# Move the node-table build into the pass loop, keep the matmul array busy with filler matmuls, and reorder the prologue loads

A Trainium2 kernel in raw Bass, reviewed for correctness before it was run.

## The reference

~~~python
import numpy as np
import jax
import jax.numpy as jnp
def _softmax(x, axis=-1):
    return jax.nn.softmax(x, axis=axis)
def _gelu(x):
    return jax.nn.gelu(x, approximate=True)
def _silu(x):
    return jax.nn.silu(x)
def _sigmoid(x):
    return jax.nn.sigmoid(x)
def _layernorm(x, axis=-1, eps=1e-05):
    m = jnp.mean(x, axis=axis, keepdims=True)
    v = jnp.var(x, axis=axis, keepdims=True)
    return (x - m) / jnp.sqrt(v + eps)
def _scatter_add(tgt, idx, src, axis=0):
    return tgt.at[idx].add(src)
def _segment_sum(src, seg, n):
    return jax.ops.segment_sum(src, seg, n)
kernel_name = 'mk_gnn_resnorm_d1_gnn_r8_2c994b'
def setup_inputs(seed: int=0):
    np.random.seed(seed)
    _w = jnp.asarray
    def _rec_inputs():
        import jax
        import jax.numpy as jnp
        _gk = jax.random.key(seed)
        x = -0.0005121 + 1.001 * jax.random.normal(jax.random.fold_in(_gk, 1), (6250, 64), jnp.float32)
        _s = jax.random.randint(jax.random.fold_in(_gk, 2), (100000,), 0, 6250, jnp.int32)
        _d = jax.random.randint(jax.random.fold_in(_gk, 3), (100000,), 0, 6250, jnp.int32)
        _loop = jnp.arange(6250, dtype=jnp.int32)
        src = jnp.concatenate([_s, _d, _loop])
        dst = jnp.concatenate([_d, _s, _loop])
        _o = jnp.argsort(dst, stable=True)
        src = src[_o]
        dst = dst[_o]
        edge_attr_64 = 0.000189758 + 1.00013 * jax.random.normal(jax.random.fold_in(_gk, 12), (206250, 64), jnp.float32)
        return (x, src, dst, edge_attr_64)
    x, src, dst, edge_attr_64 = _rec_inputs()
    def _L0_gnn_setup():
        import jax, jax.numpy as jnp
        import numpy as np
        N_NODES = 6250
        N_EDGES = 100000
        IN_NODE = 64
        IN_EDGE = 64
        HIDDEN = 128
        OUT_NODE = 64
        def _linear_params(key, fan_in, fan_out):
            k1, k2 = jax.random.split(key)
            bound = 1.0 / np.sqrt(fan_in)
            W = jax.random.uniform(k1, (fan_out, fan_in), jnp.float32, -bound, bound)
            b = jax.random.uniform(k2, (fan_out,), jnp.float32, -bound, bound)
            return (W, b)
        key = jax.random.key(seed)
        ks = jax.random.split(key, 10)
        src_node_features = jax.random.normal(ks[0], (N_NODES, IN_NODE), jnp.float32)
        edge_index = jax.random.randint(ks[1], (2, N_EDGES), 0, N_NODES, dtype=jnp.int32).astype(jnp.int64)
        edge_attr = jax.random.normal(ks[2], (N_EDGES, IN_EDGE), jnp.float32)
        u = jax.random.normal(ks[3], (1, 16), jnp.float32)
        batch = jnp.zeros((N_NODES,), jnp.int64)
        W1a, b1a = _linear_params(ks[4], IN_NODE + IN_EDGE, HIDDEN)
        W1b, b1b = _linear_params(ks[5], HIDDEN, OUT_NODE)
        W2a, b2a = _linear_params(ks[6], IN_NODE + OUT_NODE, HIDDEN)
        W2b, b2b = _linear_params(ks[7], HIDDEN, OUT_NODE)
        Wr, br = _linear_params(ks[8], OUT_NODE + IN_NODE, OUT_NODE)
        return {'src_node_features': src_node_features, 'edge_index': edge_index, 'edge_attr': edge_attr, 'u': u, 'batch': batch, 'W1a': W1a, 'b1a': b1a, 'W1b': W1b, 'b1b': b1b, 'W2a': W2a, 'b2a': b2a, 'W2b': W2b, 'b2b': b2b, 'Wr': Wr, 'br': br}
    _L0_gnn_all = _L0_gnn_setup()
    _L0_gnn_in = {k: v for k, v in _L0_gnn_all.items() if k in ('u', 'W1a', 'b1a', 'W1b', 'b1b', 'W2a', 'b2a', 'W2b', 'b2b', 'Wr', 'br')}
    del _L0_gnn_all
    return {'x': x, 'src': src, 'dst': dst, 'edge_attr_64': edge_attr_64, 'L0_gnn_u': _L0_gnn_in['u'], 'L0_gnn_W1a': _L0_gnn_in['W1a'], 'L0_gnn_b1a': _L0_gnn_in['b1a'], 'L0_gnn_W1b': _L0_gnn_in['W1b'], 'L0_gnn_b1b': _L0_gnn_in['b1b'], 'L0_gnn_W2a': _L0_gnn_in['W2a'], 'L0_gnn_b2a': _L0_gnn_in['b2a'], 'L0_gnn_W2b': _L0_gnn_in['W2b'], 'L0_gnn_b2b': _L0_gnn_in['b2b'], 'L0_gnn_Wr': _L0_gnn_in['Wr'], 'L0_gnn_br': _L0_gnn_in['br']}
def reference(x, src, dst, edge_attr_64, L0_gnn_u, L0_gnn_W1a, L0_gnn_b1a, L0_gnn_W1b, L0_gnn_b1b, L0_gnn_W2a, L0_gnn_b2a, L0_gnn_W2b, L0_gnn_b2b, L0_gnn_Wr, L0_gnn_br):
    import jax
    import jax.numpy as jnp
    def _L0_gnn_ref(src_node_features, edge_index, edge_attr, u, batch, W1a, b1a, W1b, b1b, W2a, b2a, W2b, b2b, Wr, br):
        import jax, jax.numpy as jnp
        import numpy as np
        N_NODES = 6250
        N_EDGES = 100000
        IN_NODE = 64
        IN_EDGE = 64
        HIDDEN = 128
        OUT_NODE = 64
        def _linear_params(key, fan_in, fan_out):
            k1, k2 = jax.random.split(key)
            bound = 1.0 / np.sqrt(fan_in)
            W = jax.random.uniform(k1, (fan_out, fan_in), jnp.float32, -bound, bound)
            b = jax.random.uniform(k2, (fan_out,), jnp.float32, -bound, bound)
            return (W, b)
        n_nodes = src_node_features.shape[0]
        row, col = (edge_index[0], edge_index[1])
        msg = jnp.concatenate([src_node_features[col], edge_attr], axis=1)
        h = jax.nn.relu(msg @ W1a.T + b1a)
        h = h @ W1b.T + b1b
        sums = jax.ops.segment_sum(h, row, num_segments=n_nodes)
        counts = jax.ops.segment_sum(jnp.ones((h.shape[0],), h.dtype), row, num_segments=n_nodes)
        agg = sums / jnp.maximum(counts, 1.0)[:, None]
        z = jnp.concatenate([src_node_features, agg], axis=1)
        z = jax.nn.relu(z @ W2a.T + b2a)
        z = z @ W2b.T + b2b
        out = jnp.concatenate([z, src_node_features], axis=1) @ Wr.T + br
        return out
    edge_index = jnp.stack([src, dst])
    batch0 = jnp.zeros((6250,), jnp.int32)
    x = _layernorm(x + _L0_gnn_ref(x, edge_index, edge_attr_64, L0_gnn_u, batch0, L0_gnn_W1a, L0_gnn_b1a, L0_gnn_W1b, L0_gnn_b1b, L0_gnn_W2a, L0_gnn_b2a, L0_gnn_W2b, L0_gnn_b2b, L0_gnn_Wr, L0_gnn_br), axis=-1)
    return x
_drawn_inputs = setup_inputs
def setup_inputs(seed=0):
    import zlib
    import numpy as np
    out = dict(_drawn_inputs(seed))
    spreads = {}
    factors = {'edge_attr_64': 8.0,
     'L0_gnn_W1a': 8.0,
     'L0_gnn_b1a': 30.821,
     'L0_gnn_W1b': 8.0,
     'L0_gnn_b1b': 58.172,
     'L0_gnn_b2a': 28.271,
     'L0_gnn_b2b': 11.011,
     'L0_gnn_br': 4.291}
    for name, (base, spread) in spreads.items():
        noise = np.random.default_rng([zlib.crc32(name.encode()), seed]).standard_normal(out[name].shape)
        drawn = base * np.exp(spread * noise) if base else spread * noise
        out[name] = jnp.asarray(drawn.astype(out[name].dtype))
    for name, factor in factors.items():
        out[name] = (out[name] * factor).astype(out[name].dtype)
    return out
~~~

## The kernel before

This version passed the check below.

Parts that the change does not touch are left out, as marked.

~~~python
import numpy as np
import concourse.bass as bass
from concourse import mybir
from contextlib import ExitStack
N = 6250
E = 206250
D = 64
H = 128
GE = 512
NQ = 403
NT = 4 * NQ
NBK = 13
BQ = 31
BG = 2 * BQ
NC = 49
CL = NC + 1
R = 3
KC = 120
PART = 65
ROW = R * 3 * PART + 1
RUN = 14
CAP = 128 * RUN
MARGIN = 8 * RUN
OVER = 86
STRIDE = CAP + 2 * MARGIN
ZROW = NC * STRIDE // RUN
TRASH = (ZROW + 1) * RUN
NROT = 16
ROWS = -(-(TRASH + NROT * 128) // RUN) * RUN
NX = NC * 128
WIN = 64
PB = 13
LEAD = 44
FIRST = -LEAD // 2
OCN = 42
NB = 3
CQ = 2
PARTS = 5
LINKS = 12
COPIES = 2
NP = -(-NQ // 2)
NDC = -(-NQ // 4)
NS = 8
TABLES = BQ * (NBK - 1) - 2
TAILS = TABLES + 4
BIG = 1024.0
MAGIC = 12582912.0
EPS = 1e-5
TW = 65
# ... lines 50 to 53 left out
TR = RUN // 2
TP = 2 * NC
HALF = RUN * R // 2
def program(nc, xt, dstr, srcc, dstc, ea, wpk, cst, pos3, out):
    f32, bf16, i32, i16 = mybir.dt.float32, mybir.dt.bfloat16, mybir.dt.int32, mybir.dt.int16
    ALU, ACT, AX = mybir.AluOpType, mybir.ActivationFunctionType, mybir.AxisListType
    region = nc.dram_tensor("region", [ROWS, ROW // 2], i32, kind="Internal").ap()
    runs = region.rearrange("(r k) f -> r (k f)", k=RUN)
    ptab = nc.dram_tensor("ptab", [NX, H], f32, kind="Internal").ap()
    keyd = nc.dram_tensor("keyd", [NQ, GE], bf16, kind="Internal").ap()
    ctx = ExitStack()
    with ctx:
        def sb(name, shape, dt=f32):
            return ctx.enter_context(nc.sbuf_tensor(name, shape, dt))
        def pb(name, n):
            return ctx.enter_context(nc.psum_tensor(name, [128, n], f32))
        def sem(name):
            return ctx.enter_context(nc.semaphore(name))
        W = sb("W", [128, W_ALL])
        C = sb("C", [128, C_ALL])
# ... lines 74 to 86 left out
        WRX = sb("WRX", [65, D])
        G = sb("G", [64, D])
# ... lines 89 to 106 left out
        OC = sb("OC", [128, OCN, 4, CL], bf16)
# ... lines 108 to 118 left out
        BS = sb("BS", [128, 2, 2, 2, CL], bf16)
        Dz = sb("Dz", [128, 2, 3, BG])
        S = sb("S", [128, 4, 2, 128], bf16)
# ... lines 122 to 138 left out
        Z = sb("Z", [128, 2, 3, 8, PART])
        Zb = Z[:, :, :, :, :].bitcast(bf16)
        Dzb = Dz[:, :, :, :].bitcast(bf16)
        M = sb("M", [128, 2, 4, R, 128], bf16)
# ... lines 143 to 148 left out
        OH = sb("OH", [128, 2, RUN, R, 128], bf16)
        T = sb("T", [128, NC + 1, TW])
# ... lines 151 to 155 left out
        ZT = eab[:, 1, :].rearrange("p (s f) -> p s f", s=2)
# ... lines 157 to 166 left out
        pzg = gbuf[:, 2, 0:3 * 512].rearrange("p (s f) -> p s f", s=3)
        def pz(n):
            return pzo[:, n, :] if n < 10 else pzg[:, n - 10, :]
        gw = gbuf[:, :, :].bitcast(i32)
        zero = gw[:, 2, 2048:2048 + ROW // 2]
        HH = pb("HH", 512)
        MS = pb("MS", 512)
        CK = pb("CK", 512)
        PA = pb("PA", 1024)
        PBk = pb("PBk", 1024)
        RK = pb("RK", 512)
        Q_OFT, Q_OFI, Q_OFF, Q_DEST, Q_MORE = 200, 300, 400, 464, 490
        def col(c, p=128):
            return C[0:p, c:c + 1]
        def rowsof(b):
            return 128 if b < 3 else NQ - 384
        def quads_of(c):
            return min(CQ, NQ - CQ * c)
        def bank4(n):
            return (PA, PBk)[n // 2 % 2][:, 512 * (n % 2):512 * (n % 2) + 512]
        (p_c, p_w, p_sc, p_f, p_g, p_v, p_k, p_t, p_s, p_P, p_pz, p_pt) = [sem(f"p{i}") for i in range(12)]
        p_xt = [sem(f"p_xt{k}") for k in range(4)]
        p_di = [sem(f"p_di{b}") for b in range(4)]
        def ptiles(n):
            return min(4, NC - 4 * n)
        with nc.Block() as block:
            @block.sync
            def _(e):
                e.dma_start(C[:, :], cst).then_inc(p_c, 16)
                for b in range(4):
                    n = rowsof(b)
                    e.dma_start(di[0:n, b, :], dstr[128 * b:128 * b + n, :]).then_inc(p_di[b], 16)
                e.dma_start(dc[:, :], dstc).then_inc(p_sc, 16)
                e.dma_start(sc[:, :], srcc).then_inc(p_sc, 16)
                for n in range(PB):
                    t = ptiles(n)
                    e.wait_ge(p_pz, n + 1)
                    e.dma_start(ptab[512 * n:512 * n + 128 * t, :].rearrange("(t p) f -> p t f", p=128),
                                pz(n)[:, 0:128 * t].rearrange("p (t h) -> p t h", h=H)).then_inc(p_pt, 16)
            @block.scalar
            def _(e):
                e.dma_start(W[:, :], wpk).then_inc(p_w, 16)
                for k in range(4):
                    e.dma_start(xta[:, 1664 * k:min(NX, 1664 * k + 1664)],
                                xt[:, 1664 * k:min(NX, 1664 * k + 1664)]).then_inc(p_xt[k], 16)
                e.dma_start(pos_of[:, :, :], pos3).then_inc(p_k, 16)
                e.wait_ge(p_c, 16)
                e.activation(scrap[:, :], col(C_EPS), ACT.Sqrt)
                def fold(k, o, i):
                    e.wait_ge(p_f, k)
                    e.activation(o, i, ACT.Copy).then_inc(p_g, 1)
                fold(1, WRX[0:64, :], HH[0:64, 0:D])
                fold(2, G[:, :], MS[0:64, 0:D])
                for n in range(PB):
                    w = 128 * ptiles(n)
                    e.wait_ge(p_P, n + 1)
                    e.activation(pz(n)[:, 0:w], bank4(n)[:, 0:w], ACT.Copy).then_inc(p_pz, 1)
                fold(4, Wc[:, :], HH[:, 0:D])
                fold(5, WRX[64:65, :], MS[64:65, 0:D])
                e.wait_ge(p_k, 16)
            @block.gpsimd
            def _(e):
                e.memset(Z[:, :, :, :, :], 0.0).then_inc(p_t, 1)
                e.memset(T[:, :, :], 0.0)
                e.memset(stg[:, :, :], 0.0)
                e.memset(oneg[:, :], 1.0)
# ... lines 233 to 236 left out
                e.memset(BS[:, :, :, :, :], 0.0)
                e.memset(ind[:, :], 0.0).then_inc(p_t, 1)
                e.wait_ge(p_t, 2)
                e.memset(ind[:, 62:63], 1.0)
                e.memset(Z[:, :, 1, :, 64:65], 1.0).then_inc(p_t, 1)
            @block.vector
            def _(e):
                turn = [0]
                def then(ins):
                    turn[0] += 1
                    ins.then_inc(p_v, 1)
                    e.wait_ge(p_v, turn[0])
                e.memset(span[:, :], 0.0)
                then(e.memset(base[:, :], 0.0))
                e.memset(oneb[:, :], 1.0)
                e.memset(cntS[32:64, 1::2, :], 0.0)
                e.memset(cntS[32:64, 0::2, :], 1.0)
                e.wait_ge(p_c, 16)
                e.tensor_copy(trib[:, :], C[:, C_TRI:C_TRI + 128])
                e.tensor_copy(tri50[:, :], C[0:CL, C_TRI50:C_TRI50 + CL])
                e.tensor_copy(sel[:, :], C[:, C_SEL:C_SEL + BQ])
                e.tensor_copy(rotb[:, :], C[0:1, C_ROT:C_ROT + BG])
                e.tensor_copy(carry[:, :], C[0:CL, C_NEVER:C_NEVER + 1])
                e.tensor_tensor(tri51[:, :], C[0:CL, C_TRI50:C_TRI50 + CL], C[0:CL, C_ID:C_ID + CL], ALU.add)
                e.tensor_copy(clsb[:, :], C[:, C_CLS:C_CLS + CL])
                e.tensor_copy(iotab[:, :], C[0:CL, C_IOTA:C_IOTA + KC])
                e.tensor_copy(laneb[:, :], C[:, C_LANE:C_LANE + 128])
                for b in range(4):
                    n = rowsof(b)
                    e.wait_ge(p_di[b], 16)
                    e.tensor_reduce(base[0:n, b:b + 1], di[0:n, b, :], AX.X, ALU.min)
                    then(e.tensor_reduce(big[0:n, b:b + 1], di[0:n, b, :], AX.X, ALU.max))
                    e.tensor_tensor(span[0:n, b:b + 1], big[0:n, b:b + 1], base[0:n, b:b + 1], ALU.subtract)
                e.wait_ge(p_w, 16)
                e.tensor_copy(pw[0:64, :, :], W[0:64, None, W_E:W_E + H].to_broadcast([64, 4, H]))
                then(e.memset(spi[:, 0:1], 0))
                e.tensor_reduce(span[:, 4:5], span[:, 0:4], AX.X, ALU.max).then_inc(p_s, 1)
                e.wait_ge(p_f, 3)
                then(e.tensor_reduce(spm[:, 0:1], RK[0:1, 0:128], AX.X, ALU.max))
                then(e.tensor_scalar(spi[0:1, 1:2], spm[:, 0:1], 0.0, None, ALU.max))
                then(e.tensor_scalar(spi[0:1, 2:3], spi[0:1, 1:2], 0x7FC0, None, ALU.bitwise_and))
                e.wait_ge(p_t, 3)
                then(e.tensor_scalar(state[0:1, 0:1], spi[0:1, 2:3], 1.0 / 64, 1.0, ALU.mult, ALU.add))
                then(e.memset(trip[:, :], 1))
            @block.tensor
            def _(e):
                mid = C[0:64, C_MID:C_MID + D]
                e.wait_ge(p_c, 16)
                e.wait_ge(p_w, 16)
                e.matmul(HH[:, 0:D], W[0:64, W_RX:W_RX + 2 * D], mid, start=True, stop=False)
                e.matmul(HH[:, 0:D], C[0:64, C_ID2:C_ID2 + 2 * D], mid, start=False, stop=True).then_inc(p_f, 1)
                e.matmul(MS[0:64, 0:D], W[0:64, W_RZ:W_RZ + D], mid, start=True, stop=True).then_inc(p_f, 1)
                for n in range(PB):
                    for k in range(min(4, (512 * n + 511) // 1664 + 1)):
                        e.wait_ge(p_xt[k], 16)
                    if n >= 4:
                        e.wait_ge(p_pz, n - 3)
                    for t in range(ptiles(n)):
                        last = e.matmul(bank4(n)[:, 128 * t:128 * t + 128],
                                        xta[:, 512 * n + 128 * t:512 * n + 128 * t + 128],
                                        W[0:65, W_XA:W_XA + H], start=True, stop=True)
                    last.then_inc(p_P, 1)
                    if n == 8:
                        e.wait_ge(p_s, 1)
                        e.matmul(RK[0:1, 0:128], span[:, 4:5], ident, start=True, stop=True).then_inc(p_f, 1)
                e.wait_ge(p_g, 2)
                e.matmul(HH[:, 0:D], W[0:64, W_2B:W_2B + H], G[:, :], start=True, stop=True).then_inc(p_f, 1)
                e.matmul(MS[64:65, 0:D], W[0:64, W_B2B:W_B2B + 1], G[:, :], start=True, stop=False)
                e.matmul(MS[64:65, 0:D], W[0:64, W_BR:W_BR + 1], mid, start=False, stop=True).then_inc(p_f, 1)
        trips = nc.alloc_registers("trips", engines=mybir.ALL_ENGINES)
        nc.regs_mov(trips, 1)
# ... lines 308 to 312 left out
        s_nx = [sem(f"s_nx{i}") for i in range(2)]
        s_ob = [sem(f"s_ob{i}") for i in range(3)]
        s_xo = [sem(f"s_xo{i}") for i in range(2)]
        (s_key, s_dg, s_bb, s_bc, s_zz,
         s_idx, s_oc, s_rk, s_ch1, s_cc, s_S, s_dst, s_tab, s_tail,
         s_oh, s_h, s_relu, s_msg, s_x, s_r, s_l, s_M, s_pA, s_pB, s_eA, s_eB,
         s_OHv, s_acc, s_ad, s_nt, s_tx, s_zt, s_z1, s_r1, s_y, s_sq, s_var, s_rt, s_fin, s_sw, s_zr, s_zs, s_id) = [
            sem(f"s{i}") for i in range(43)]
        again = [*s_ch, *s_pw, *s_sc, *s_gb, *s_kw, *s_nx, *s_ob, *s_xo,
                 s_key, s_dg, s_bb, s_bc, s_zz,
                 s_idx, s_oc, s_rk, s_ch1, s_cc, s_S, s_dst, s_tab, s_tail,
                 s_oh, s_h, s_relu, s_msg, s_x, s_r, s_l, s_M, s_pA, s_pB, s_eA, s_eB,
                 s_OHv, s_acc, s_ad, s_nt, s_tx, s_zt, s_z1, s_r1, s_y, s_sq, s_var, s_rt, s_fin, s_sw, s_zr, s_zs, s_id]
        TURNS = range(FIRST, NP + 2)
        def block_at(i, lag):
            return (i + lag) // BQ if (i + lag) % BQ == 0 and 0 <= (i + lag) // BQ < NBK else None
        def pe_ranks(i):
            return (0 <= i + 42 < NQ or 0 <= i + 5 < NQ or 0 <= i + 4 < NQ or block_at(i, 11) is not None
                    or block_at(i, 10) is not None or block_at(i, 7) is not None or i in (TABLES + 1, TABLES + 2))
# ... lines 332 to 341 left out
        NPAIR = (NC + 1) // 2
        NBAT = -(-NC // 4)
# ... lines 344 to 347 left out
        with nc.Fori(0, trips) as _k:
            with nc.Block() as block:
                @block.sync
                def _(e):
# ... lines 352 to 365 left out
                    def load_window(q):
                        w = e.value_load(wb[q % 128:q % 128 + 1, q // 128:q // 128 + 1], min_val=0, max_val=NX - WIN)
                        if q >= 4:
                            e.wait_ge(s_h, q - 3)
                        e.dma_start(pw[64:128, q % 4, :], ptab[bass.ds(w, WIN), :]).then_inc(s_pw[q % 4], 16)
                    for c in range(NB):
                        load_chunk(c)
                    e.wait_ge(p_pt, 16 * PB)
                    for c in range(NP):
                        if c >= NB:
                            load_chunk(c)
                        for q in range(CQ * c, CQ * c + quads_of(c)):
                            load_window(q)
                        if c == 40:
                            e.wait_ge(s_zz, 1)
                            e.dma_start(region[ZROW * RUN:ZROW * RUN + RUN, :], zero[0:RUN, :]).then_inc(s_zr, 16)
                    def load_x(n):
                        if n >= 2:
                            e.wait_ge(s_y, n - 1)
                        w = 128 * in_batch(n)
                        e.dma_start(ZT[64:128, n % 2, 0:w], xt[0:64, 512 * n:512 * n + w]).then_inc(s_nx[n % 2], 16)
                        e.dma_start(xo[:, n % 2, 0:w], xt[:, 512 * n:512 * n + w]).then_inc(s_xo[n % 2], 16)
                    e.wait_ge(s_h, NQ)
                    load_x(0)
                    load_x(1)
                    for n in range(NBAT):
                        k = in_batch(n)
                        if n + 2 < NBAT:
                            load_x(n + 2)
                        e.wait_ge(s_fin, n + 1)
                        if n < NBAT - 1:
                            e.dma_start(out[512 * n:512 * n + 512, :].rearrange("(c p) f -> p c f", p=128),
# ... lines 398 to 403 left out
                def _(e):
                    for b in range(4):
                        e.wait_ge(s_dg, b + 1)
                        n = rowsof(b)
                        e.matmul(RK[:, 128 * b:128 * b + n], C[0:n, C_ONES:C_ONES + 128], diag[0:n, b, 0:n],
                                 start=True, stop=True).then_inc(s_bb, 1)
                    def hidden(q):
                        c = q // CQ
# ... lines 412 to 417 left out
                        e.matmul(HH[:, :], pw[:, q % 4, :], eab[:, c % NB, at_q:at_q + GE],
                                 start=True, stop=True).then_inc(s_h, 1)
                    def message(q, j):
                        if j == 0:
# ... lines 422 to 429 left out
                    def permute(q, h, beside=None):
                        P = (PA, PBk)[h]
                        if h == 0:
                            e.wait_ge(s_l, q // 2 + 1)
                            e.wait_ge(s_M, q + 1)
                        if q >= 1:
                            e.wait_ge((s_eA, s_eB)[h], q)
                        for j in range(R):
                            for t in range(2):
                                last = e.matmul(P[:, 256 * j:256 * j + 3 * PART].rearrange("p (k f) -> p k f", k=3),
                                                M[:, q % 2, 2 * h + t, j, :],
                                                Zb[:, q // 2 % 2, :, 4 * (q % 2) + 2 * h + t, 1::2],
                                                start=t == 0, stop=t == 1)
                                if (j, t) == (R - 1, 1):
                                    last.then_inc((s_pA, s_pB)[h], 1)
                                if beside is not None and (j, t) in ((0, 1), (2, 0)):
                                    message(beside, 2 * h + j // 2)
                    def rank(i, beside=None):
# ... lines 448 to 535 left out
                                            C[0:NC, C_ID:C_ID + NC], start=True, stop=True)
                        if i == TABLES + 2:
                            e.wait_ge(s_tab, 8)
                            last = e.matmul(RK[:, Q_MORE:Q_MORE + 1], C[0:1, C_ONES:C_ONES + 128], state[0:1, 2:3],
                                            start=True, stop=True)
                        last.then_inc(s_rk, 1)
                    e.wait_ge(s_bc, 1)
                    for m in TURNS:
                        if 0 <= 2 * m < NQ:
                            hidden(2 * m)
                        if 0 <= 2 * m - 3 < NQ:
                            permute(2 * m - 3, 0)
                            permute(2 * m - 3, 1)
                        if 0 <= 2 * m + 1 < NQ:
                            hidden(2 * m + 1)
                        rank(2 * m)
                        even = 2 * m if 0 <= 2 * m < NQ else None
                        odd = 2 * m + 1 if 0 <= 2 * m + 1 < NQ else None
                        if 0 <= 2 * m - 2 < NQ:
                            permute(2 * m - 2, 0, even)
                            permute(2 * m - 2, 1, even)
                        elif even is not None:
                            for j in range(4):
                                message(even, j)
                        rank(2 * m + 1, odd)
                    def gather_sum(c):
                        e.wait_ge(s_gb[c % 3], 16 * (c // 3 + 1))
                        if c >= 4 and c % 2 == 0:
                            e.wait_ge(s_ad, 3 * (c // 2 - 1))
                        o = PA[:, 512 * (c // 2 % 2) + 256 * (c % 2):512 * (c // 2 % 2) + 256 * (c % 2) + 3 * PART]
                        for k in range(RUN):
                            if k % TR == 0:
                                e.wait_ge(s_OHv, 2 * c + k // TR + 1)
                            for j in range(R):
                                last = e.matmul(o, OH[:, c % 2, k, j, :],
                                                gb[:, c % 3, ROW * k + 3 * PART * j:ROW * k + 3 * PART * (j + 1)],
                                                start=k == 0 and j == 0, stop=k == RUN - 1 and j == R - 1)
                        last.then_inc(s_acc, 1)
                    def turn(n):
                        e.wait_ge(s_nt, n + 1)
                        if n >= 2:
                            e.wait_ge(s_zt, n - 1)
                        for k in range(in_batch(n)):
                            last = e.transpose(PBk[0:64, 512 * (n % 2) + 128 * k:512 * (n % 2) + 128 * k + 128],
                                               NTb[:, n % 2, k, :], ident)
                        last.then_inc(s_tx, 1)
                    def first(n):
                        e.wait_ge(s_zt, n + 1)
                        e.wait_ge(s_nx[n % 2], 16 * (n // 2 + 1))
                        if n >= 1:
                            e.wait_ge(s_r1, n)
                        w = 128 * in_batch(n)
                        e.matmul(HH[:, 0:w], W[:, W_2O:W_2O + H], ZT[:, n % 2, 0:w],
                                 start=True, stop=True).then_inc(s_z1, 1)
                    def second(n):
                        e.wait_ge(s_r1, n + 1)
                        e.wait_ge(s_xo[n % 2], 16 * (n // 2 + 1))
                        if n >= 2:
                            e.wait_ge(s_fin, n - 1)
                        for k in range(in_batch(n)):
                            o = (MS, RK)[n % 2][:, D * k:D * k + D]
                            p = slice(128 * k, 128 * k + 128)
                            e.matmul(o, z1[:, n % 2, p], Wc[:, :], start=True, stop=False)
                            last = e.matmul(o, xo[:, n % 2, p], WRX[:, :], start=False, stop=True)
                        last.then_inc(s_y, 1)
                    e.wait_ge(s_eA, NQ)
                    e.wait_ge(s_eB, NQ)
# ... lines 603 to 622 left out
                def _(e):
                    def relu(q):
                        e.wait_ge(s_h, q + 1)
                        if q >= 2:
                            e.wait_ge(s_msg, q // 2)
                        e.activation(hT[:, q % 2, :], HH[:, :], ACT.Relu).then_inc(s_relu, 1)
                    def copy_id(m):
                        n = 4 * of_pair(m)
# ... lines 631 to 635 left out
                    def copy_x(m):
                        n = 4 * of_pair(m)
                        e.wait_ge(s_msg, m + 1)
                        e.activation(Z[:, m % 2, 0, 0:n, 0:D],
                                     MS[:, 0:n * D].rearrange("p (j f) -> p j f", f=D), ACT.Copy).then_inc(s_x, 1)
                    def copy_chain(i):
                        b = block_at(i, 12)
                        if b is not None:
                            e.wait_ge(s_rk, pe_count[i])
                            e.activation(cntS[32:32 + BQ, :, :], CK[32:32 + BQ, 0:4 * CL].rearrange(
                                "p (t c) -> p t c", t=4), ACT.Copy).then_inc(s_cc, 1)
                            e.activation(BS[32:32 + BQ, b % 2, :, 1, :], CK[32:32 + BQ, 0:4 * CL].rearrange(
                                "p (g t c) -> p g t c", g=2, t=2)[:, :, 0, :], ACT.Copy).then_inc(s_cc, 1)
                    def evict(q, h):
                        g = 2 * q + h
# ... lines 651 to 654 left out
                            for b in range(4):
                                e.wait_ge(s_kw[b], 16)
                        P = (PA, PBk)[h]
                        e.activation(stb[:, g % NS, 0:9 * PART].rearrange("p (j f) -> p j f", j=R),
                                     P[0:KC, 0:768].rearrange("p (j f) -> p j f", j=R)[:, :, 0:3 * PART],
                                     ACT.Copy).then_inc((s_eA, s_eB)[h], 1)
                    for m in TURNS:
                        if 0 <= 2 * m < NQ:
                            relu(2 * m)
                        copy_chain(2 * m - 1)
                        if 0 <= 2 * m - 3 < NQ:
                            evict(2 * m - 3, 0)
                            evict(2 * m - 3, 1)
# ... lines 668 to 677 left out
                    def copy_zt(n):
                        w = 128 * in_batch(n)
                        e.wait_ge(s_tx, n + 1)
                        if n >= 2:
                            e.wait_ge(s_y, n - 1)
                        e.activation(ZT[0:64, n % 2, 0:w], PBk[0:64, 512 * (n % 2):512 * (n % 2) + w],
                                     ACT.Copy).then_inc(s_zt, 1)
                    def relu2(n):
                        w = 128 * in_batch(n)
                        e.wait_ge(s_z1, n + 1)
                        if n >= 2:
                            e.wait_ge(s_y, n - 1)
                        e.activation(z1[:, n % 2, 0:w], HH[:, 0:w], ACT.Relu,
                                     bias=W[:, W_B2A:W_B2A + 1]).then_inc(s_r1, 1)
                    def square(n):
                        k = in_batch(n)
                        e.wait_ge(s_y, n + 1)
                        if n >= 2:
                            e.wait_ge(s_var, n - 1)
                        e.activation(sq[:, n % 2, 0:k, :], (MS, RK)[n % 2][:, 0:D * k].rearrange("p (k f) -> p k f", f=D),
                                     ACT.Square).then_inc(s_sq, 1)
                    def root(n):
                        k = in_batch(n)
                        e.wait_ge(s_var, n + 1)
                        e.activation(cnt[:, n % 2, 2, 0:k], cnt[:, n % 2, 1, 0:k], ACT.Sqrt, bias=col(C_EPS),
                                     scale=1.0 / D).then_inc(s_rt, 1)
                    def ids(c):
                        e.wait_ge(s_gb[c % 3], 16 * (c // 3 + 1))
                        if c >= 2:
                            e.wait_ge(s_OHv, 2 * (c - 2) + 2)
                        of = gb[:, c % 3, :].rearrange("p (k w) -> p k w", w=ROW)[:, :, 0:9 * PART].rearrange(
                            "p k (j f) -> p k j f", j=R)[:, :, :, D:D + 1]
                        e.activation(ids2[:, c % 2, :, :].rearrange("p (k j) u -> p k j u", j=R),
                                     of.to_broadcast([128, RUN, R, 2]), ACT.Copy).then_inc(s_id, 1)
                    for c in range(NC + 16):
                        if c < NC:
                            ids(c)
                        for after, step in ((8, copy_zt), (9, relu2), (10, square), (12, root)):
                            n = (c - after) // 4
                            if c >= after and (c - after) % 4 == 0 and n < NBAT:
                                step(n)
                @block.vector
                def _(e):
                    links = [0]
                    def link(ins):
                        links[0] += 1
                        ins.then_inc(s_ch1, 1)
                    def after_link():
                        e.wait_ge(s_ch1, links[0])
                    def windows(b):
                        n = rowsof(b)
                        e.tensor_scalar(wb[0:n, b:b + 1], base[0:n, b:b + 1], float(NX - WIN), None, ALU.min)
                        e.tensor_scalar(wf[0:n, b:b + 1], base[0:n, b:b + 1], float(NX - WIN), None, ALU.min).then_inc(s_sw, 1)
                        e.tensor_scalar(diag[0:n, b, 0:n], C[0:n, C_ID:C_ID + n], base[0:n, b:b + 1], None,
                                        ALU.mult).then_inc(s_dg, 1)
                    def keys(b):
                        n = rowsof(b)
                        e.wait_ge(s_sw, b + 1)
                        e.tensor_scalar(keyb[0:n, b, :], di[0:n, b, :], wf[0:n, b:b + 1], None, ALU.subtract).then_inc(s_key, 1)
                    def index(b):
                        n = 4 * BQ
# ... lines 739 to 742 left out
                        e.tensor_tensor(kd[:, :].rearrange("p (q t) -> p q t", t=4), d.rearrange("p (q t) -> p q t", t=4),
                                        baseB[:, BQ * b:BQ * b + BQ, None].to_broadcast([128, BQ, 4]),
                                        ALU.subtract).then_inc(s_idx, 1)
                        e.tensor_scalar(hi[:, :], s, 0x7F80, None, ALU.bitwise_and).then_inc(s_idx, 1)
                        e.wait_ge(s_idx, m + 1)
                        e.tensor_scalar(off_any[:, :], kd[:, :], 0x7FC0, None, ALU.bitwise_and).then_inc(s_idx, 1)
                        e.wait_ge(s_idx, m + 2)
                        e.tensor_tensor(lid[:, n * (b % 4):n * (b % 4) + n], s, hi[:, :], ALU.subtract).then_inc(s_idx, 1)
                        e.wait_ge(s_idx, m + 3)
                        e.scalar_tensor_tensor(cls[:, n * (b % 2):n * (b % 2) + n, :], off_any[:, :, None].to_broadcast([128, n, 2]), float(128 * NC / WIN),
                                               hi[:, :, None].to_broadcast([128, n, 2]), ALU.mult, ALU.max).then_inc(s_idx, 1)
                    def classes(m):
                        q, n = 2 * m, 4 * of_pair(m)
# ... lines 756 to 770 left out
                    def rest(m):
                        n = 4 * of_pair(m)
                        e.wait_ge(s_x, m + 1)
                        e.tensor_tensor(Z[:, m % 2, 1, 0:n, 0:D],
                                        MS[:, 0:n * D].rearrange("p (j f) -> p j f", f=D),
                                        Zb[:, m % 2, 0, 0:n, 1:2 * D:2], ALU.subtract).then_inc(s_r, 1)
                    def low(m):
                        n = 4 * of_pair(m)
                        e.wait_ge(s_r, m + 1)
                        e.tensor_tensor(Zb[:, m % 2, 2, 0:n, 1:2 * D:2], Z[:, m % 2, 1, 0:n, 0:D],
                                        Zb[:, m % 2, 1, 0:n, 1:2 * D:2], ALU.subtract).then_inc(s_l, 1)
                    def places(q, h):
                        if h == 0:
# ... lines 784 to 847 left out
                    def tables():
                        e.tensor_scalar(vrow[:, :], RK[:, Q_OFF:Q_OFF + NC], col(C_14P), None, ALU.is_gt).then_inc(s_tab, 1)
                        e.tensor_reduce(state[0:1, 1:2], RK[0:1, Q_OFT:Q_OFT + NC], AX.X, ALU.max).then_inc(s_tab, 1)
                        e.tensor_copy(ntwo[:, :], RK[0:TP, Q_MORE + 1:Q_MORE + 2]).then_inc(s_tab, 1)
                        e.wait_ge(s_tab, 5)
# ... lines 853 to 867 left out
                        e.scalar_tensor_tensor(tidx[:, :], C[0:TP, C_TAIL:C_TAIL + TR], ntwo[:, 0:1],
                                               over[:, 0:1].to_broadcast([TP, TR]), ALU.add, ALU.add).then_inc(s_tab, 1)
                    def next_pass():
                        e.tensor_copy(moreB[:, :], RK[:, Q_MORE:Q_MORE + 1]).then_inc(s_tab, 1)
# ... lines 872 to 904 left out
                    e.wait_ge(s_bc, 1)
                    e.wait_ge(p_sc, 32)
                    def busy(i):
                        return (0 <= i + 4 < NQ and ((i + 4) % 4 == 3 or i + 4 == NQ - 1)) or any(
                            block_at(i, lag) is not None for lag in (11, 10, 7))
                    index(0)
                    for m in TURNS:
                        ranks(2 * m - 1)
                        if 0 <= m + LEAD // 2 < NP and not busy(2 * m - 1):
                            classes(m + LEAD // 2)
                        if 0 <= m - 1 < NP:
                            rest(m - 1)
                            low(m - 1)
                            places(2 * m - 2, 0)
# ... lines 919 to 937 left out
                    def same_node(c):
                        e.wait_ge(s_id, c + 1)
                        if c >= 2:
                            e.wait_ge(s_acc, c - 1)
                        for h in range(2):
                            e.tensor_tensor(
                                OH[:, c % 2, TR * h:TR * h + TR, :, :].rearrange("p k j (n u) -> p (k j) n u", u=2),
                                lane2[:, None, :, :].to_broadcast([128, HALF, 64, 2]),
                                ids2[:, c % 2, HALF * h:HALF * h + HALF, None, :].to_broadcast([128, HALF, 64, 2]),
                                ALU.is_equal).then_inc(s_OHv, 1)
                    def add(p):
                        n = in_pair(p)
                        e.wait_ge(s_acc, 2 * p + n)
                        t = T[:, 2 * p:2 * p + n, :]
                        a = PA[:, 512 * (p % 2):512 * (p % 2) + 512].rearrange("p (c f) -> p c f", c=2)
                        e.tensor_tensor(t[:, :, 0:D], t[:, :, 0:D], a[:, 0:n, 0:D], ALU.add).then_inc(s_ad, 1)
                        e.wait_ge(s_ad, 3 * p + 1)
                        e.tensor_tensor(t, t, a[:, 0:n, PART:2 * PART], ALU.add).then_inc(s_ad, 1)
                        e.wait_ge(s_ad, 3 * p + 2)
                        e.tensor_tensor(t, t, a[:, 0:n, 2 * PART:3 * PART], ALU.add).then_inc(s_ad, 1)
                    def mean(n):
                        k = in_batch(n)
                        t = T[:, 4 * n:4 * n + k, :]
                        e.wait_ge(s_ad, 3 * min(NPAIR, 2 * n + 2))
                        e.tensor_scalar(cnt[:, n % 2, 0, 0:k], t[:, :, D], 1.0, None, ALU.max).then_inc(s_sw, 1)
                        e.tensor_tensor(bt[:, 0:k, :], W[:, None, W_BB:W_BB + D].to_broadcast([128, k, D]),
                                        t[:, :, D:D + 1].to_broadcast([128, k, D]), ALU.mult).then_inc(s_sw, 1)
                        e.wait_ge(s_sw, 4 + 4 * n + 1)
                        e.reciprocal(cnt[:, n % 2, 3, 0:k], cnt[:, n % 2, 0, 0:k]).then_inc(s_sw, 1)
                        e.wait_ge(s_sw, 4 + 4 * n + 2)
                        e.tensor_tensor(ut[:, 0:k, :], bt[:, 0:k, :], t[:, :, 0:D], ALU.add).then_inc(s_sw, 1)
                        e.wait_ge(s_sw, 4 + 4 * n + 4)
                        if n >= 2:
                            e.wait_ge(s_tx, n - 1)
                        e.tensor_tensor(NTb[:, n % 2, 0:k, :], ut[:, 0:k, :],
                                        cnt[:, n % 2, 3, 0:k, None].to_broadcast([128, k, D]), ALU.mult).then_inc(s_nt, 1)
                    def variance(n):
                        k = in_batch(n)
                        e.wait_ge(s_sq, n + 1)
                        if n >= 2:
                            e.wait_ge(s_rt, n - 1)
                        e.tensor_reduce(cnt[:, n % 2, 1, 0:k], sq[:, n % 2, 0:k, :], AX.X, ALU.add).then_inc(s_var, 1)
                    def finish(n):
# ... lines 981 to 1038 left out
def constants():
# ... lines 1040 to 1063 left out
    c[0:NC, C_TWO:C_TWO + TP] = np.tile(np.eye(NC), 2)
# ... lines 1065 to 1070 left out
def kernel(**inputs):
# ... lines 1072 to 1099 left out
    args = [nc.dram_tensor(n, v.shape, mybir.dt.from_np(v.dtype), kind="ExternalInput").ap()
            for n, v in arrays.items()]
    out = nc.dram_tensor("out_y", (N, D), mybir.dt.float32, kind="ExternalOutput").ap()
# ... lines 1103 to 1106 left out
~~~

## The change

The change shortens the prologue. The `ptab` projection (`xta` times `W_XA`, evicted to `pz`, stored to DRAM) moves out of the first block into the start of each pass, where it overlaps the key and base work. `xta` is reloaded at the end of a pass, once the gather buffers are free. The `dst` loads and span reductions come first, split over two issuing engines, and dummy matmuls of ones into `HH` keep the TensorEngine clock warm before and during the lead-in turns.

~~~diff
--- before.py
+++ after.py
@@ -25,8 +25,10 @@
 STRIDE = CAP + 2 * MARGIN
 ZROW = NC * STRIDE // RUN
 TRASH = (ZROW + 1) * RUN
 NROT = 16
+WARM = 12
+CHAIN = -6
 ROWS = -(-(TRASH + NROT * 128) // RUN) * RUN
 NX = NC * 128
 WIN = 64
 PB = 13
@@ -183,29 +185,28 @@
         def quads_of(c):
             return min(CQ, NQ - CQ * c)
         def bank4(n):
             return (PA, PBk)[n // 2 % 2][:, 512 * (n % 2):512 * (n % 2) + 512]
-        (p_c, p_w, p_sc, p_f, p_g, p_v, p_k, p_t, p_s, p_P, p_pz, p_pt) = [sem(f"p{i}") for i in range(12)]
+        (p_c, p_w, p_sc, p_f, p_g, p_v, p_k, p_t, p_s, p_one) = [sem(f"p{i}") for i in range(10)]
         p_xt = [sem(f"p_xt{k}") for k in range(4)]
         p_di = [sem(f"p_di{b}") for b in range(4)]
         def ptiles(n):
             return min(4, NC - 4 * n)
+        def spin(e, n):
+            e.matmul(HH[:, 0:128 * n], oneb[:, :], oneb[:, None, :].to_broadcast([128, n, 128]), start=True, stop=True)
         with nc.Block() as block:
             @block.sync
             def _(e):
+                for b in range(2):
+                    e.dma_start(di[0:128, b, :], dstr[128 * b:128 * b + 128, :]).then_inc(p_di[b], 16)
                 e.dma_start(C[:, :], cst).then_inc(p_c, 16)
-                for b in range(4):
+                e.dma_start(dc[:, :], dstc).then_inc(p_sc, 16)
+                e.dma_start(sc[:, :], srcc).then_inc(p_sc, 16)
+            @block.scalar
+            def _(e):
+                for b in range(2, 4):
                     n = rowsof(b)
                     e.dma_start(di[0:n, b, :], dstr[128 * b:128 * b + n, :]).then_inc(p_di[b], 16)
-                e.dma_start(dc[:, :], dstc).then_inc(p_sc, 16)
-                e.dma_start(sc[:, :], srcc).then_inc(p_sc, 16)
-                for n in range(PB):
-                    t = ptiles(n)
-                    e.wait_ge(p_pz, n + 1)
-                    e.dma_start(ptab[512 * n:512 * n + 128 * t, :].rearrange("(t p) f -> p t f", p=128),
-                                pz(n)[:, 0:128 * t].rearrange("p (t h) -> p t h", h=H)).then_inc(p_pt, 16)
-            @block.scalar
-            def _(e):
                 e.dma_start(W[:, :], wpk).then_inc(p_w, 16)
                 for k in range(4):
                     e.dma_start(xta[:, 1664 * k:min(NX, 1664 * k + 1664)],
                                 xt[:, 1664 * k:min(NX, 1664 * k + 1664)]).then_inc(p_xt[k], 16)
@@ -216,15 +217,10 @@
                     e.wait_ge(p_f, k)
                     e.activation(o, i, ACT.Copy).then_inc(p_g, 1)
                 fold(1, WRX[0:64, :], HH[0:64, 0:D])
                 fold(2, G[:, :], MS[0:64, 0:D])
-                for n in range(PB):
-                    w = 128 * ptiles(n)
-                    e.wait_ge(p_P, n + 1)
-                    e.activation(pz(n)[:, 0:w], bank4(n)[:, 0:w], ACT.Copy).then_inc(p_pz, 1)
                 fold(4, Wc[:, :], HH[:, 0:D])
                 fold(5, WRX[64:65, :], MS[64:65, 0:D])
-                e.wait_ge(p_k, 16)
             @block.gpsimd
             def _(e):
                 e.memset(Z[:, :, :, :, :], 0.0).then_inc(p_t, 1)
                 e.memset(T[:, :, :], 0.0)
@@ -246,12 +242,20 @@
                     turn[0] += 1
                     ins.then_inc(p_v, 1)
                     e.wait_ge(p_v, turn[0])
                 e.memset(span[:, :], 0.0)
+                e.memset(oneb[:, :], 1.0).then_inc(p_one, 1)
                 then(e.memset(base[:, :], 0.0))
-                e.memset(oneb[:, :], 1.0)
                 e.memset(cntS[32:64, 1::2, :], 0.0)
                 e.memset(cntS[32:64, 0::2, :], 1.0)
+                for b in range(4):
+                    n = rowsof(b)
+                    e.wait_ge(p_di[b], 16)
+                    e.tensor_reduce(base[0:n, b:b + 1], di[0:n, b, :], AX.X, ALU.min)
+                    then(e.tensor_reduce(big[0:n, b:b + 1], di[0:n, b, :], AX.X, ALU.max))
+                    e.tensor_tensor(span[0:n, b:b + 1], big[0:n, b:b + 1], base[0:n, b:b + 1], ALU.subtract)
+                then(e.memset(spi[:, 0:1], 0))
+                e.tensor_reduce(span[:, 4:5], span[:, 0:4], AX.X, ALU.max).then_inc(p_s, 1)
                 e.wait_ge(p_c, 16)
                 e.tensor_copy(trib[:, :], C[:, C_TRI:C_TRI + 128])
                 e.tensor_copy(tri50[:, :], C[0:CL, C_TRI50:C_TRI50 + CL])
                 e.tensor_copy(sel[:, :], C[:, C_SEL:C_SEL + BQ])
@@ -260,18 +264,10 @@
                 e.tensor_tensor(tri51[:, :], C[0:CL, C_TRI50:C_TRI50 + CL], C[0:CL, C_ID:C_ID + CL], ALU.add)
                 e.tensor_copy(clsb[:, :], C[:, C_CLS:C_CLS + CL])
                 e.tensor_copy(iotab[:, :], C[0:CL, C_IOTA:C_IOTA + KC])
                 e.tensor_copy(laneb[:, :], C[:, C_LANE:C_LANE + 128])
-                for b in range(4):
-                    n = rowsof(b)
-                    e.wait_ge(p_di[b], 16)
-                    e.tensor_reduce(base[0:n, b:b + 1], di[0:n, b, :], AX.X, ALU.min)
-                    then(e.tensor_reduce(big[0:n, b:b + 1], di[0:n, b, :], AX.X, ALU.max))
-                    e.tensor_tensor(span[0:n, b:b + 1], big[0:n, b:b + 1], base[0:n, b:b + 1], ALU.subtract)
                 e.wait_ge(p_w, 16)
                 e.tensor_copy(pw[0:64, :, :], W[0:64, None, W_E:W_E + H].to_broadcast([64, 4, H]))
-                then(e.memset(spi[:, 0:1], 0))
-                e.tensor_reduce(span[:, 4:5], span[:, 0:4], AX.X, ALU.max).then_inc(p_s, 1)
                 e.wait_ge(p_f, 3)
                 then(e.tensor_reduce(spm[:, 0:1], RK[0:1, 0:128], AX.X, ALU.max))
                 then(e.tensor_scalar(spi[0:1, 1:2], spm[:, 0:1], 0.0, None, ALU.max))
                 then(e.tensor_scalar(spi[0:1, 2:3], spi[0:1, 1:2], 0x7FC0, None, ALU.bitwise_and))
@@ -280,26 +276,18 @@
                 then(e.memset(trip[:, :], 1))
             @block.tensor
             def _(e):
                 mid = C[0:64, C_MID:C_MID + D]
+                e.wait_ge(p_one, 1)
+                for k in range(WARM):
+                    spin(e, 4)
                 e.wait_ge(p_c, 16)
                 e.wait_ge(p_w, 16)
                 e.matmul(HH[:, 0:D], W[0:64, W_RX:W_RX + 2 * D], mid, start=True, stop=False)
                 e.matmul(HH[:, 0:D], C[0:64, C_ID2:C_ID2 + 2 * D], mid, start=False, stop=True).then_inc(p_f, 1)
                 e.matmul(MS[0:64, 0:D], W[0:64, W_RZ:W_RZ + D], mid, start=True, stop=True).then_inc(p_f, 1)
-                for n in range(PB):
-                    for k in range(min(4, (512 * n + 511) // 1664 + 1)):
-                        e.wait_ge(p_xt[k], 16)
-                    if n >= 4:
-                        e.wait_ge(p_pz, n - 3)
-                    for t in range(ptiles(n)):
-                        last = e.matmul(bank4(n)[:, 128 * t:128 * t + 128],
-                                        xta[:, 512 * n + 128 * t:512 * n + 128 * t + 128],
-                                        W[0:65, W_XA:W_XA + H], start=True, stop=True)
-                    last.then_inc(p_P, 1)
-                    if n == 8:
-                        e.wait_ge(p_s, 1)
-                        e.matmul(RK[0:1, 0:128], span[:, 4:5], ident, start=True, stop=True).then_inc(p_f, 1)
+                e.wait_ge(p_s, 1)
+                e.matmul(RK[0:1, 0:128], span[:, 4:5], ident, start=True, stop=True).then_inc(p_f, 1)
                 e.wait_ge(p_g, 2)
                 e.matmul(HH[:, 0:D], W[0:64, W_2B:W_2B + H], G[:, :], start=True, stop=True).then_inc(p_f, 1)
                 e.matmul(MS[64:65, 0:D], W[0:64, W_B2B:W_B2B + 1], G[:, :], start=True, stop=False)
                 e.matmul(MS[64:65, 0:D], W[0:64, W_BR:W_BR + 1], mid, start=False, stop=True).then_inc(p_f, 1)
@@ -315,15 +303,15 @@
         s_xo = [sem(f"s_xo{i}") for i in range(2)]
         (s_key, s_dg, s_bb, s_bc, s_zz,
          s_idx, s_oc, s_rk, s_ch1, s_cc, s_S, s_dst, s_tab, s_tail,
          s_oh, s_h, s_relu, s_msg, s_x, s_r, s_l, s_M, s_pA, s_pB, s_eA, s_eB,
-         s_OHv, s_acc, s_ad, s_nt, s_tx, s_zt, s_z1, s_r1, s_y, s_sq, s_var, s_rt, s_fin, s_sw, s_zr, s_zs, s_id) = [
-            sem(f"s{i}") for i in range(43)]
+         s_OHv, s_acc, s_ad, s_nt, s_tx, s_zt, s_z1, s_r1, s_y, s_sq, s_var, s_rt, s_fin, s_sw, s_zr, s_zs, s_id, s_P, s_pz, s_pt, s_xr) = [
+            sem(f"s{i}") for i in range(47)]
         again = [*s_ch, *s_pw, *s_sc, *s_gb, *s_kw, *s_nx, *s_ob, *s_xo,
                  s_key, s_dg, s_bb, s_bc, s_zz,
                  s_idx, s_oc, s_rk, s_ch1, s_cc, s_S, s_dst, s_tab, s_tail,
                  s_oh, s_h, s_relu, s_msg, s_x, s_r, s_l, s_M, s_pA, s_pB, s_eA, s_eB,
-                 s_OHv, s_acc, s_ad, s_nt, s_tx, s_zt, s_z1, s_r1, s_y, s_sq, s_var, s_rt, s_fin, s_sw, s_zr, s_zs, s_id]
+                 s_OHv, s_acc, s_ad, s_nt, s_tx, s_zt, s_z1, s_r1, s_y, s_sq, s_var, s_rt, s_fin, s_sw, s_zr, s_zs, s_id, s_P, s_pz, s_pt, s_xr]
         TURNS = range(FIRST, NP + 2)
         def block_at(i, lag):
             return (i + lag) // BQ if (i + lag) % BQ == 0 and 0 <= (i + lag) // BQ < NBK else None
         def pe_ranks(i):
@@ -369,9 +357,14 @@
                             e.wait_ge(s_h, q - 3)
                         e.dma_start(pw[64:128, q % 4, :], ptab[bass.ds(w, WIN), :]).then_inc(s_pw[q % 4], 16)
                     for c in range(NB):
                         load_chunk(c)
-                    e.wait_ge(p_pt, 16 * PB)
+                    for n in range(PB):
+                        t = ptiles(n)
+                        e.wait_ge(s_pz, n + 1)
+                        e.dma_start(ptab[512 * n:512 * n + 128 * t, :].rearrange("(t p) f -> p t f", p=128),
+                                    pz(n)[:, 0:128 * t].rearrange("p (t h) -> p t h", h=H)).then_inc(s_pt, 16)
+                    e.wait_ge(s_pt, 16 * PB)
                     for c in range(NP):
                         if c >= NB:
                             load_chunk(c)
                         for q in range(CQ * c, CQ * c + quads_of(c)):
@@ -433,8 +426,10 @@
                             e.wait_ge(s_l, q // 2 + 1)
                             e.wait_ge(s_M, q + 1)
                         if q >= 1:
                             e.wait_ge((s_eA, s_eB)[h], q)
+                        else:
+                            e.wait_ge(s_pz, PB)
                         for j in range(R):
                             for t in range(2):
                                 last = e.matmul(P[:, 256 * j:256 * j + 3 * PART].rearrange("p (k f) -> p k f", k=3),
                                                 M[:, q % 2, 2 * h + t, j, :],
@@ -538,8 +533,18 @@
                             e.wait_ge(s_tab, 8)
                             last = e.matmul(RK[:, Q_MORE:Q_MORE + 1], C[0:1, C_ONES:C_ONES + 128], state[0:1, 2:3],
                                             start=True, stop=True)
                         last.then_inc(s_rk, 1)
+                    for n in range(PB):
+                        for k in range(min(4, (512 * n + 511) // 1664 + 1)):
+                            e.wait_ge(p_xt[k], 16)
+                        if n >= 4:
+                            e.wait_ge(s_pz, n - 3)
+                        for t in range(ptiles(n)):
+                            last = e.matmul(bank4(n)[:, 128 * t:128 * t + 128],
+                                            xta[:, 512 * n + 128 * t:512 * n + 128 * t + 128],
+                                            W[0:65, W_XA:W_XA + H], start=True, stop=True)
+                        last.then_inc(s_P, 1)
                     e.wait_ge(s_bc, 1)
                     for m in TURNS:
                         if 0 <= 2 * m < NQ:
                             hidden(2 * m)
@@ -547,8 +552,10 @@
                             permute(2 * m - 3, 0)
                             permute(2 * m - 3, 1)
                         if 0 <= 2 * m + 1 < NQ:
                             hidden(2 * m + 1)
+                        if m < 0:
+                            spin(e, 1 if m < CHAIN else 4)
                         rank(2 * m)
                         even = 2 * m if 0 <= 2 * m < NQ else None
                         odd = 2 * m + 1 if 0 <= 2 * m + 1 < NQ else None
                         if 0 <= 2 * m - 2 < NQ:
@@ -556,8 +563,11 @@
                             permute(2 * m - 2, 1, even)
                         elif even is not None:
                             for j in range(4):
                                 message(even, j)
+                        if CHAIN <= m < 0:
+                            spin(e, 4)
+                            spin(e, 4)
                         rank(2 * m + 1, odd)
                     def gather_sum(c):
                         e.wait_ge(s_gb[c % 3], 16 * (c // 3 + 1))
                         if c >= 4 and c % 2 == 0:
@@ -657,8 +667,12 @@
                         P = (PA, PBk)[h]
                         e.activation(stb[:, g % NS, 0:9 * PART].rearrange("p (j f) -> p j f", j=R),
                                      P[0:KC, 0:768].rearrange("p (j f) -> p j f", j=R)[:, :, 0:3 * PART],
                                      ACT.Copy).then_inc((s_eA, s_eB)[h], 1)
+                    for n in range(PB):
+                        w = 128 * ptiles(n)
+                        e.wait_ge(s_P, n + 1)
+                        e.activation(pz(n)[:, 0:w], bank4(n)[:, 0:w], ACT.Copy).then_inc(s_pz, 1)
                     for m in TURNS:
                         if 0 <= 2 * m < NQ:
                             relu(2 * m)
                         copy_chain(2 * m - 1)
@@ -711,12 +725,18 @@
                                      of.to_broadcast([128, RUN, R, 2]), ACT.Copy).then_inc(s_id, 1)
                     for c in range(NC + 16):
                         if c < NC:
                             ids(c)
+                        if c == NC + 1:
+                            e.wait_ge(s_acc, NC)
+                            for k in range(4):
+                                e.dma_start(xta[:, 1664 * k:min(NX, 1664 * k + 1664)],
+                                            xt[:, 1664 * k:min(NX, 1664 * k + 1664)]).then_inc(s_xr, 16)
                         for after, step in ((8, copy_zt), (9, relu2), (10, square), (12, root)):
                             n = (c - after) // 4
                             if c >= after and (c - after) % 4 == 0 and n < NBAT:
                                 step(n)
+                    e.wait_ge(s_xr, 64)
                 @block.vector
                 def _(e):
                     links = [0]
                     def link(ins):
@@ -908,8 +928,10 @@
                         return (0 <= i + 4 < NQ and ((i + 4) % 4 == 3 or i + 4 == NQ - 1)) or any(
                             block_at(i, lag) is not None for lag in (11, 10, 7))
                     index(0)
                     for m in TURNS:
+                        if m == 0:
+                            e.wait_ge(p_k, 16)
                         ranks(2 * m - 1)
                         if 0 <= m + LEAD // 2 < NP and not busy(2 * m - 1):
                             classes(m + LEAD // 2)
                         if 0 <= m - 1 < NP:
~~~

## The check

The check is the build for the chip, then a run in the instruction-level simulator with its race detector on. The run must end, and the outputs must be finite and agree with the reference within bounds. The ways it can end:

A. it passes
B. a data race: two accesses to the same memory (SBUF, PSUM or DRAM) that nothing orders, a PSUM bank conflict among them
C. a semaphore race: a wait that different increments can meet, or an increment or clear that is not ordered with a wait and can change what the wait sees
D. deadlock or hang: instructions wait on each other for ever, whether the build finds the cycle, the simulator stops, or the run times out
E. NaN or inf turns up in an output or on the way
F. wrong values: finite, but they differ from the reference by more than the check allows
G. a read of memory that was never written or still holds another tile's data, or an access out of bounds
H. the build refuses the kernel: no space, an operand or instruction that the hardware rules do not allow, or a check of the builder such as low-precision accumulation
I. the chip stops the program with an error

## The review, before the run

**PA/PBk during the table build.** `bank4(n)` cycles four distinct banks.
- PE reuses a bank at n>=4 after `e.wait_ge(s_pz, n - 3)`, which is the completion of copy n-4.
- Scalar copies n after `s_P >= n+1`.
- The next user is `permute(0, h)`. Its new `else: e.wait_ge(s_pz, PB)` covers both halves, so all 13 evictions precede it.
- `evict` follows the copies on Scalar. No visible code touches these banks in the lead-in turns. Safe.

**pz to ptab to pw.** The 13 `pz` slots are distinct, so none is reused within a pass. Sync stores slot n after `s_pz >= n+1` and waits for `16 * PB` = 208, the full total of `s_pt`, before any `load_window`. No partial DMA count is relied on. `pzg` is `gbuf[:, 2, 0:1536]` and `zero` starts at word 2048 of that slot, so they do not overlap.

**xta lifetime.** This place deserves the least trust, because the alias line is left out. `xta` needs 6272 words per partition. Slots 0 and 1 of `gbuf` hold 2 × 4102 = 8204, and `pzg` and `zero` both sit in slot 2. So `xta` most likely lies over slots 0 and 1.
- PE now reads it inside the loop, after `p_xt[k]`.
- Those slots are next written by the gathers. These need the region scatters, which need evictions, which need `permute(0)`, which follows the table matmuls on PE. The order holds.
- The residual risk is an unshown lead-in temporary sharing that memory.

**Reload.** At c = 50 Scalar waits `s_acc >= NC` (49), the total of `gather_sum` increments.
- `gather_sum(48)` waits for `s_OHv`, which waits for `s_id`. The PE reads, the Scalar `ids` reads and the gather DMAs into `gb` are therefore all finished.
- `s_xr` receives 4 × 16 and is waited at 64 before the block ends. A second pass may safely see a stale `p_xt >= 16`.

**Deadlock at that wait.** Before c = 50 Scalar has issued all `ids`, `copy_zt` and `relu2` up to n=10, and `square` and `root` up to n=9.
- `gather_sum(48)` needs `same_node(48)` and `s_ad >= 69`, that is `add(22)`. Neither depends on `square(10)`.
- With the staggering implied by offsets 8 to 12, PE and Vector reach chunk 48 without later Scalar steps.
- At loop start Scalar's first work is the 13 copies, which depend only on PE. PE's preceding diagonal matmuls depend only on Vector's `windows`. No cycle appears.

**Filler matmuls.** `spin` writes only `HH`, at m<0 and in the prologue.
- `hidden` first writes `HH` at m=0, and nobody reads the filler. Prologue folds of `HH` finish before the block boundary.
- The Trainium skill's "TensorE: Matmul & The Clock Gate" says matmuls complete in program order, so repeated unsynchronised PE writes to `HH` are ordered.
- Each filler uses `start=True, stop=True`. Under the zero-region rule in the skill's "PSUM — Partial Sum Buffer", only written-bits of `HH` are cleared. Groups in CK, RK and MS are unaffected.
- `oneb` is set before `p_one`. The output is at most 512 fp32, exactly one bank.
- Two build doubts remain: `oneb` must be [128,128], and the output is 2-D while the moving operand is [128, n, 128]. `permute` reshapes its output to match, whereas `spin` relies on element counts agreeing.

**Prologue counts.** `p_f` still runs HH, MS, RK, HH, MS, so waits 1, 2, 3, 4 and 5 keep their meaning. `p_s` now comes before Vector's `p_c` wait, and PE needs it only after `p_c` and `p_w`. The span reduction still follows a `then(...)` that drains earlier Vector writes. `di` rows 0 to 3 keep one semaphore each.

**pos_of.** The wait on `p_k` moves from Scalar's prologue to Vector at m=0. By its name and shape `pos_of` feeds `places`, which starts at m=1. PE then sees it only through `s_M`.

**Semaphores.** The four new ones are added to both the allocation (47 names) and `again`. Every increment of these four is waited for inside its block, so their clears are ordered.

**Numerics.** The table uses the same fp32 matmul and copy as before.

A 0.76, B 0.08, C 0.02, D 0.03, E 0.01, F 0.02, G 0.01, H 0.06, I 0.01
Forecast: A

## The result

The version passed the check. It also gave the right result on a Trainium2 chip.

## Which parts matter

Each of these was run through the same check:

- the change without its part at lines 661 to 912 (from `for m in TURNS:`) of the kernel before: deadlocked ("DeadlockException: Deadlock detected! / simulate(): machine quiescent with 39 timeline(s) still parked — deadlock: /   core 0 I-232: parked on SemWait { wait: SyncWait { sync_type: semaphore, id: 191, ant_name: Some("s44"), wait_mode: sem_ge_imm, wait_value: Some(1), wait_reg: None }, receive_overhead_ns: 0 }")

## Why

**What the run decides.** With the part from `for m in TURNS:` at lines 661 to 912 left out, the simulator deadlocked on "s44", `wait_value: Some(1)`. Counting the names in the after version's semaphore tuple from `s_key` as s0 gives `s_P` = s43 and `s_pz` = s44.

- Two engines can park on `s_pz` at 1. PE does so in its table loop at n = 4, on `e.wait_ge(s_pz, n - 3)`, before `e.wait_ge(s_bc, 1)` and its turns. Sync does so at n = 0, on `e.wait_ge(s_pz, n + 1)`, after its first `load_chunk` calls.
- The only visible increment is Scalar's `e.activation(pz(n)[:, 0:w], bank4(n)[:, 0:w], ACT.Copy).then_inc(s_pz, 1)`, just before Scalar's `for m in TURNS:`.

PE and Sync therefore wait for Scalar. With those copies gone, no visible line raises `s_pz`. The message does not say which of the two waiters it lists.

**Why the full version does not hang there.** Scalar's copies come first on Scalar in the pass, apart from lines that are left out. They need only `s_P`. PE raises `s_P` for n = 0 to 3 without any `s_pz` wait, so copy 0 releases PE's n = 4 and the exchange runs to n = 12.

**PSUM banks.** `bank4(n)` uses four banks in turn. The reuse at n waits for copy n − 4. `permute(0, 0)` is the next visible user and waits for `s_pz` at 13. A second chain orders it too: it waits for `s_l`, which follows `low(0)`, `rest(0)`, `s_x` and `copy_x(0)`, and that copy comes after the 13 evictions on Scalar. Leaving out only the new `else` was not run, and it may be redundant.

**The table in DRAM.** Sync waits for `16 * PB` = 208 on `s_pt` before any `load_window`. The Trainium skill's "DMA: Bandwidth & Descriptors" says that an intermediate count on a shared semaphore does not tell which bytes have landed. A wait for less than the total could let a window read rows not yet stored (not run).

**Filler matmuls.** `spin` writes `HH` on PE only, and only for m < 0 inside the pass. `hidden(0)` comes at m = 0 on the same engine. Each filler opens and closes its own group. A filler placed between `hidden` and `relu` would overwrite the activations (not run).

**Reload of `xta`.** It is issued at c = 50, after `e.wait_ge(s_acc, NC)`. By then all 49 gathers have been summed, and `e.wait_ge(s_xr, 64)` holds the block until all four loads land. Before c = 50 Scalar has issued `copy_zt` and `relu2` through n = 10 and `square` and `root` through n = 9. `gather_sum(48)` needs `s_ad` at 69, which `add(22)` completes. The pass shows that the hidden Vector and PE schedules do not need `square(10)` earlier.

**Clears between trips.** All four new semaphores are in `again`. One left uncleared would let a later trip's waits pass on old counts (not run).

**Not settled.** The part left out held three pieces: the copies, the reload and the `p_k` wait on Vector. The deadlock is explained by the copies alone, so it says nothing of the other two. The data that the reload brings in matter only if a second pass runs, and no result shows how many passes ran. The memory behind `xta` and `pz(0)` to `pz(9)` is defined in lines left out; that nothing live overlaps it rests on the passing check.

## On a chip

The kernel gave the right result on a Trainium2 chip, so for this input correctness is not left open. Whether the filler matmuls keep the array's clock up and make the kernel faster is a matter of timing on the chip, and nothing shown measures it; nor is any input shown to need a second pass there.

## The review in hindsight

The review forecast A and was right. The deciding step was the cycle check at the start of the pass: "Scalar's first work is the 13 copies, which depend only on PE." Together with the bank reuse four groups of tiles later, this closes the loop between `s_P` and `s_pz`. It is the very link whose removal deadlocked on s44.

The count at the reload also held. It set the steps Scalar had issued before c = 50 against `s_ad >= 69`, and so tested the one new wait on Scalar that could have closed a cycle late in the pass.

Two points are thinner than they read. "The 13 `pz` slots are distinct, so none is reused within a pass" is stated flatly, although only the three slots in `pzg` are defined in the lines shown; slots 0 to 9 deserved the same caution that the review gave to `xta`. On `permute(0)` it credits only the new `else`, while the visible chain from `copy_x(0)` through `rest` and `low` to `s_l` already orders the same accesses. Neither affects the forecast. The two build doubts, the size of `oneb` and the 2-D output against a 3-D moving operand, were fair and the build answered them.

## What to carry to other kernels

When a producer and consumer pair moves from a prologue into a loop body, find what raises each new semaphore and check that it can get there without needing anything that comes after the waits it is to release; here, with that part missing, the simulator stopped on `s_pz` at 1. Check also that the new semaphores are cleared between trips, and that the shared DMA count is waited for at its full total. A buffer that the loop overwrites must be reloaded after the last use of whatever overwrote it, and the reload must have landed before the next trip reads it; a run with a single trip would not test that the reloaded data are right.
